# A change to a kernel

A Trainium2 kernel in raw Bass. Each change is traced through the code before it is run; then its result is given, and at the end why.

## The inputs

From the reference program:

~~~python
kernel_name = 'mk_flamingo_gated_d2_seqx_r2_d0c4ad'
~~~

The reference program's inputs, by name, type and shape:

~~~text
x: float32 [4, 1024, 1024]
ctx_2048: float32 [4, 1024, 1024]
g_xattn: float32 [2]
g_ffn: float32 [2]
L0_ffn_weight: float32 [1024, 1024]
L0_ffn_norm_weight: float32 [1024]
L1_ffn_router_w: float32 [1024, 8]
L1_ffn_Wa: float32 [8, 1024, 128]
L1_ffn_Wb: float32 [8, 128, 1024]
~~~

## The kernel

This version passes the check below. Parts that the changes do not touch are left out, as marked.

~~~python
from contextlib import ExitStack
import concourse.bass as bass
from concourse import mybir
P = 128
B, S, D = 4, 1024, 1024
TILES = B * S // P
PER_BATCH = S // P
KB = D // P
HALF = 512
E, RANK = 8, 128
HEAD_ROWS = 128
FP8_MAX, ACT_EPS, W_EPS = 448.0, 1e-4, 1e-6
LN_EPS, RMS_EPS = 1e-5, 1e-6
QP, SCALE_EPS = 127.0, 1e-5
NORM_EPS = 1e-12
AMP = 256.0
W_AMP = 2.0 ** 15
PROB_AMP = 1024.0
HID_SHRINK = 2.0 ** -12
ROUND_INT = 1.5 * 2.0 ** 23
ROUND_FP8 = 1.5 * 2.0 ** 20
STEP_FP8 = 2.0 ** 20
FP8_MIN_NORMAL = 2.0 ** -6
EXP_MASK = 0x7F80
SPLIT7 = 2.0 ** 17 + 1.0
TINY = 1e-17
F32, F16, BF16 = mybir.dt.float32, mybir.dt.float16, mybir.dt.bfloat16
U32, U16 = mybir.dt.uint32, mybir.dt.uint16
ALU = mybir.AluOpType
ACT = mybir.ActivationFunctionType
AX = mybir.AxisListType
ds = bass.ds
FIRST, LAST = -10, TILES + 1
C_ABS, C_ROUND, C_FILL, C_MAX = 10, 9, 8, 19
PREP = 24
X_RING, C_RING = 7, 12
# ... lines 37 to 42 stand in the diff
X_EARLY = 2
PREP_TILES = (25, 26, 27)
FILL = 2.0 ** 8
class Signal:
    def __init__(self, sem, per):
        self.sem, self.per = sem, per
    def at(self, tile, k=None, shift=0):
        return tile * self.per + (self.per * shift + (self.per if k is None else k))
def flamingo_two_layers(nc, x, ctx_in, g_xattn, g_ffn, w0, gamma, router_w, wa, wb, out):
    x_rows = x.rearrange("b s d -> (b s) d")
    c_rows = ctx_in.rearrange("b s d -> (b s) d")
    c_columns = ctx_in.rearrange("b (s r) (k q) -> b k s r q", s=GROUPS, k=KB)
    c_sets = ctx_in.rearrange("b (s r) (k q) -> b r s k q", s=GROUPS, k=KB)
    o_rows = out.rearrange("b s d -> (b s) d")
    x1_rows = nc.dram_tensor("x1_scratch", (B * S, D), F32, kind="Internal").ap()
    def rows(t, tile):
        return t[ds(tile * P, P), :]
    with ExitStack() as stack:
        def sb(name, shape, dt=F32):
            return stack.enter_context(nc.sbuf_tensor(name, shape, dt))
        def signal(name, per=1):
            return Signal(stack.enter_context(nc.semaphore(name)), per)
        def signals(name, n, per=1):
            return [signal(f"{name}{i}", per) for i in range(n)]
        tern = sb("tern", [P, KB, D], F16)
        wa_both = sb("wa_both", [P, 2, KB, D], F16)
        wa_hi, wa_lo = wa_both[:, 0], wa_both[:, 1]
        wb_hi, wb_lo = sb("wb_hi", [P, E, D], F16), sb("wb_lo", [P, E, D], F16)
        probs = sb("probs", [P, 2 * KB * D], F16)
        arena = [None, None] + [sb(f"arena{i}", [P, KB * D], F16) for i in range(2, 4)]
        slot = [sb(f"slot{i}", [P, D]) for i in range(14)]
        gamma_b = sb("gamma_b", [P, D])
        rw_hl = sb("rw_hl", [P, KB, 2 * E], F16)
        gate_in, gate = sb("gate_in", [P, 4]), sb("gate", [P, 4])
        neg_half, neg_one = sb("neg_half", [P, TILES]), sb("neg_one", [P, 1])
        half_pow = sb("half_pow", [P, 2])
        head_tab = sb("head_tab", [P, TILES, 3])
        row_tab = sb("row_tab", [P, TILES, 2])
        row_ab = sb("row_ab", [P, TILES])
# ... lines 82 to 122 left out
        BK = PER_BATCH * KB
        own_block, csafe = slot[13][:, HALF:HALF + BK], slot[13][:, HALF + BK:HALF + 2 * BK]
        cjunk = slot[13][:, HALF + 2 * BK:HALF + 3 * BK]
        cam = slot[13][:, HALF + 3 * BK:HALF + 3 * BK + 2 * PER_BATCH].rearrange("p (b i) -> p b i", b=2)
        diag = slot[13][:, D - 2 * P:D].bitcast(F16).rearrange("p (b n) -> p b n", b=2)
        cham, crh, cbm, crb = small(PER_BATCH), small(PER_BATCH), small(), small()
# ... lines 129 to 136 left out
        ea, ec, eden, erec = (small(TILES) for i in range(4))
# ... lines 138 to 178 left out
        cf_d, cf_k, cf_diag, cf_tab = signal("cf_d", 12), signal("cf_k", 2), signal("cf_diag", 2), signal("cf_tab", 4)
        c_a, c_s, c_u, c_q = (signal(f"c_{n}") for n in ("a", "s", "u", "q"))
        c_fill, c_out = signal("c_fill", 2), signal("c_out", 2)
# ... lines 182 to 186 left out
        mm1, e_x1, x1_out, e_st, e_sq, e_max = (signal("mm1"), signal("e_x1"), signal("x1_out", 16), signal("e_st"),
                                                signal("e_sq"), signal("e_max"))
        st_in, st_red = signals("st_in", 2, 16), signal("st_red")
        s0_in, s0_red, gamma_in = signal("s0_in", 16), signal("s0_red"), signal("gamma_in", 16)
        wf_dve, wf_pe, wf_pool = signal("wf_dve"), signal("wf_pe"), signal("wf_pool")
        wf_root = signal("wf_root")
        wp_in, w_n, w_clip, w_tern, w_turned = (signals("wp_in", 2, 48), signal("w_n"), signal("w_clip"), signal("w_tern"),
                                                signal("w_turned", 16))
        w_hi_set, w_lo_set = signal("w_hi_set", 2), signal("w_lo_set", 2)
        g_pool, g_dve, g_pe, go = signal("g_pool"), signal("g_dve"), signal("g_pe"), signal("go")
        xa_in, s2_y, s2_qt, s2_mm, s2_x2 = (signals("xa_in", 3, 16), signal("s2_y", 3), signal("s2_qt", 16),
                                            signal("s2_mm"), signal("s2_x2"))
        l3_st, l3_p, l3_t, l3_hi, l3_lo = (signal("l3_st", 3), signal("l3_p", 3), signal("l3_t"), signal("l3_hi"),
                                           signal("l3_lo"))
        kx_in, k_hi, k_lo, k_turned = signal("kx_in", 16), signal("k_hi"), signal("k_lo"), signal("k_turned", 16)
        s_sc, s_mx, s_nb, s_exp, s_ri = (signal("s_sc", 8), signal("s_mx", 8), signal("s_nb", 8),
                                         signal("s_exp", 8), signal("s_ri", 16))
        s_ph, s_pl, s_pv, s_x3 = signal("s_ph", 8), signal("s_pl", 8), signal("s_pv", 2), signal("s_x3", 2)
        s_pt = signal("s_pt0", 16 * KB // 2), signal("s_pt1", 16 * KB // 2)
        l4_st, l4_p, l4_n, l4_t, l4_hi, l4_lo = (signal("l4_st", 3), signal("l4_p", 3), signal("l4_n", 4),
                                                 signal("l4_t"), signal("l4_hi"), signal("l4_lo"))
        m_turned, r_mm, r_d, r_exp, r_comb = (signal("m_turned", 16), signal("r_mm"), signal("r_d", 11),
                                              signal("r_exp"), signal("r_comb", 2))
        h_mm, h_s, h_hi, h_lo, h_turned = (signal("h_mm", 2), signal("h_s", 2), signal("h_hi", 2), signal("h_lo", 2),
                                           signal("h_turned", 16))
        h_part = signals("h_part", 2, 32)
        o_mm, o_x4, o_out = signal("o_mm", 2), signal("o_x4", 2), signal("o_out", 16)
        block = stack.enter_context(nc.Block())
        def weight_tile(kind, r):
            if kind == 0:
                return w0[ds(r * P, P), :]
            if kind == 1:
                return wa[:, ds(r * P, P), :].rearrange("e k r -> k e r")
            return wb[ds(r, 1), :, :].rearrange("e r n -> (e r) n")
        def weight_slot(t, kind):
            return t.rearrange("p (e r) -> p e r", e=E) if kind == 1 else t
        def after(eng, sig, tile, k=None):
            if tile >= 0:
                eng.wait_ge(sig.sem, sig.at(tile, k))
# ... lines 226 to 232 stand in the diff
            return start <= m < TILES
        def load_c_rows(eng, m, r):
            b, i = divmod(m, PER_BATCH)
            ring = c_in[m % C_RING]
            eng.dma_start(C[m % C_RING][:, r * P:(r + 1) * P], c_sets[b, i * CHUNK + r]).then_inc(ring.sem, 16)
        def load_c_columns(eng, m, count, k, sig):
            b, i = divmod(m, PER_BATCH)
            at = m % C_RING
            if at == C_RING - 1:
                ring, first = slot[4][:], 0
            else:
                ring, first = (tern, wb_hi, wb_lo)[at // 4][:].rearrange("p e n -> p (e n)").bitcast(F32), at % 4
            dst = ring[k::KB, first * D:(first + count) * D].rearrange("p (r q) -> p r q", q=P)
            src = c_columns[b, k][:, i * CHUNK:(i + count) * CHUNK]
            eng.dma_start(dst, src).then_inc(sig.sem, 16)
        def c_loaded(eng, m):
            for g, (first, count) in enumerate(C_GROUPS):
                if first <= m < first + count:
                    eng.wait_ge(c0_in[g].sem, c0_in[g].at(0))
                    return
            if C_PAIRS.get(m, 1) == 0:
                m -= 1
            earlier = [k for k in range(C_RING, m) if k % C_RING == m % C_RING and C_PAIRS.get(k, 1)]
            eng.wait_ge(c_in[m % C_RING].sem, c_in[m % C_RING].at(len(earlier)))
        @block.sync
        def _(sp):
            def load_c(m):
                count = C_PAIRS.get(m, 1)
                if count == 0:
                    return
                after(sp, c_q, m + count - 1 - C_RING)
                if count == 2:
                    for k in range(KB):
                        load_c_columns(sp, m, count, k, c_in[m % C_RING])
                else:
                    for r in range(CHUNK):
                        load_c_rows(sp, m, r)
            for n in range(X_EARLY):
                sp.dma_start(XP[n], rows(x_rows, n)).then_inc(x_in[n].sem, 16)
# ... lines 272 to 280 left out
                if n >= X_RING:
                    sp.wait_ge(x1_out.sem, x1_out.at(n - X_RING))
                    sp.wait_ge(e_sq.sem, e_sq.at(n - X_RING))
                sp.dma_start(XP[n % X_RING], rows(x_rows, n)).then_inc(x_in[n % 2].sem, 16)
            def load_stat(t):
                kind, r = divmod(t, KB)
                after(sp, st_red, t - 2)
                sp.dma_start(weight_slot(WST[t % 2][:], kind + 1), weight_tile(kind + 1, r)).then_inc(st_in[t % 2].sem, 16)
            def load_sum(t):
                if t == 0:
                    sp.wait_ge(gsq.sem, 1)
                after(sp, s0_red, t - 1)
                if t < KB:
                    sp.dma_start(gamma_b[:], weight_tile(0, t)).then_inc(s0_in.sem, 16)
                else:
                    sp.dma_start(gamma_b[:], gamma.partition_broadcast(P)).then_inc(gamma_in.sem, 16)
            def load_prep(r):
                if r < 2:
                    sp.wait_ge(st_red.sem, st_red.at(2 * KB - 1))
                    sp.wait_ge(c_q.sem, c_q.at(TILES - 1))
                else:
                    sp.wait_ge(w_lo_set.sem, w_lo_set.at(r - 2))
                    sp.wait_ge(w_tern.sem, w_tern.at(r - 2))
                if r == KB // 2 + 1:
                    sp.wait_ge(x1_out.sem, x1_out.at(PREP_TILES[-1]))
                    sp.wait_ge(e_sq.sem, e_sq.at(PREP_TILES[-1]))
                for kind in range(3):
                    sp.dma_start(weight_slot(raw(kind, r), kind), weight_tile(kind, r)).then_inc(wp_in[r % 2].sem, 16)
            def turn_x(n):
                sp.wait_ge(x_hi.sem, x_hi.at(n))
                sp.wait_ge(x_lo.sem, x_lo.at(n))
                after(sp, mm1, n - 2)
                for i in range(2):
                    sp.dma_start_transpose(blocks(XT[n % 2][i]), XHL[n % 2][i]).then_inc(x_turned[n % 2].sem, 16)
            def turn_w0(r):
                sp.wait_ge(w_tern.sem, w_tern.at(r))
                sp.dma_start_transpose(tern[:, :, r * P:(r + 1) * P], W0T).then_inc(w_turned.sem, 16)
            def store_x1(n):
                sp.wait_ge(e_x1.sem, e_x1.at(n))
# ... lines 320 to 327 stand in the diff
                if is_c(j + C_MAX + 1, C_RING):
# ... lines 329 to 334 stand in the diff
                    turn_w0(j - PREP)
                if is_x(j - 1):
                    store_x1(j - 1)
                if SUM_FROM - 1 <= j < SUM_FROM + KB:
                    load_sum(j - SUM_FROM + 1)
                for r in range(KB):
                    late = 1 if r % 2 and r > KB // 2 else 2
                    if j == PREP - late + r:
                        load_prep(r)
            sp.wait_ge(x1_out.sem, x1_out.at(TILES - 1))
            for n in range(3):
                sp.dma_start(X2[n][:], rows(x1_rows, n)).then_inc(xa_in[n].sem, 16)
            sp.wait_ge(w_lo_set.sem, w_lo_set.at(KB - 1))
            sp.dma_start(KX[:], rows(c_rows, 0)).then_inc(kx_in.sem, 16)
            sp.wait_ge(go.sem, 1)
            def load_k(n):
                after(sp, k_lo, n - 1)
                sp.dma_start(KX[:], rows(c_rows, n)).then_inc(kx_in.sem, 16)
            def load_x1(n):
                if n >= 3:
                    sp.wait_ge(s_x3.sem, s_x3.at(n - 3))
                sp.dma_start(X2[n % 3][:], rows(x1_rows, n)).then_inc(xa_in[n % 3].sem, 16)
            def store_last(h):
                cols = slice(h * HALF, (h + 1) * HALF)
                sp.wait_ge(o_x4.sem, o_x4.at(TILES - 1, h + 1))
                sp.dma_start(rows(o_rows, TILES - 1)[:, cols], X3[(TILES - 1) % 2][:, cols]).then_inc(o_out.sem, 16)
            def turn_hidden_half(n, h):
                sp.wait_ge(h_hi.sem, h_hi.at(n, h + 1))
                sp.wait_ge(h_lo.sem, h_lo.at(n, h + 1))
                after(sp, o_mm, n - 1)
                for part in range(2):
                    first = part * KB + h * KB // 2
                    sp.dma_start_transpose(blocks(HT)[:, first:first + KB // 2], T42[:, first * P:(first + KB // 2) * P])\
                      .then_inc(h_part[h].sem, 16)
            def store_out(n):
                sp.wait_ge(o_x4.sem, o_x4.at(n))
                sp.dma_start(rows(o_rows, n), X3[n % 2]).then_inc(o_out.sem, 16)
            def turn_quantised(n):
                sp.wait_ge(s2_y.sem, s2_y.at(n))
# ... lines 374 to 397 left out
            for n in range(-2, TILES + 2):
# ... lines 399 to 415 left out
                if before and n - 2 < TILES - 1:
# ... lines 417 to 426 left out
            for h in range(2):
                turn_hidden_half(TILES - 1, h)
            for h in range(2):
                store_last(h)
            sp.wait_ge(o_out.sem, o_out.at(TILES))
        @block.gpsimd
        def _(pool):
# ... lines 434 to 463 left out
            def c_tables(b):
                heads = slice(b * PER_BATCH, (b + 1) * PER_BATCH)
                pool.wait_ge(cf_d.sem, cf_d.at(b, 8))
# ... lines 467 to 495 left out
            for n in range(X_EARLY):
                x_rstd(n)
            for n in range(X_EARLY):
                x_round(n)
            for n in range(X_EARLY):
                x_low(n)
            for j in range(FIRST, LAST + 1):
                if is_c(j + C_ROUND):
                    c_round(j + C_ROUND)
                if is_x(j + 4) and j + 4 >= X_EARLY:
                    x_rstd(j + 4)
                if is_x(j + 2) and j + 2 >= X_EARLY:
# ... lines 508 to 512 left out
                if j in TABLE_STEPS:
                    c_tables((j + C_ABS) // PER_BATCH)
# ... lines 515 to 518 left out
                if j == TILES - 1:
                    row_norms(0, 0, TILES - 2)
            row_norms(1, TILES - 2, 2)
# ... lines 522 to 551 left out
            for n in range(-1, TILES + 1):
# ... lines 553 to 580 left out
        def _(act):
# ... lines 582 to 602 left out
            def c_abs(m):
                b, i = divmod(m, PER_BATCH)
                if i == 0:
                    act.wait_ge(cf_k.sem, cf_k.at(b))
                after(act, c_q, m - 2)
                act.activation(CSTEP[m % 2], C[m % C_RING], ACT.Abs, scale=cstep[:, b % 2:b % 2 + 1]).then_inc(c_a.sem, 1)
            def c_evict(m, half):
                b, i = divmod(m, PER_BATCH)
                act.wait_ge(c_fill.sem, c_fill.at(m, half + 1))
                if i == 0:
                    after(act, mm1, (b - 1) * PER_BATCH - 1)
                r = i * CHUNK + half * HALF_CHUNK
                act.activation(w_out[b % 2][:, :, :, r:r + HALF_CHUNK], filled, ACT.Identity, scale=1.0 / FILL)\
                   .then_inc(c_out.sem, 1)
            def x1_square(n):
                act.wait_ge(e_st.sem, e_st.at(n))
                after(act, e_max, n - 1)
                act.activation(SQ, XP[n % X_RING], ACT.Square, bias=row_tab[:, n, 0:1],
                               accum_out=row_tab[:, n, 1:2]).then_inc(e_sq.sem, 1)
            def weight_high(r):
                act.wait_ge(wp_in[r % 2].sem, wp_in[r % 2].at(r // 2))
                if r >= KB // 2:
                    act.wait_ge(w_lo_set.sem, w_lo_set.at(KB // 2 - 1))
                act.activation(raw(0, r), raw(0, r), ACT.Identity, scale=winv[:]).then_inc(w_n.sem, 1)
                act.activation(wa_hi[:, r, :], raw(1, r), ACT.Identity, scale=wamp[:, 0:1]).then_inc(w_hi_set.sem, 1)
                act.activation(wb_hi[:, r, :], raw(2, r), ACT.Identity, scale=wamp[:, 1:2]).then_inc(w_hi_set.sem, 1)
            def weight_stat(t):
                act.wait_ge(st_in[t % 2].sem, st_in[t % 2].at(t // 2))
                act.activation(WST[t % 2][:], WST[t % 2][:], ACT.Square, accum_out=wst[:, KB + t:KB + t + 1])\
                   .then_inc(st_red.sem, 1)
            for n in range(X_EARLY):
                centre(n)
            for n in range(X_EARLY):
                x_scale(n)
            for n in range(X_EARLY):
                x_high(n)
            for j in range(FIRST, LAST + 1):
                if j == -5:
                    act.wait_ge(const_in.sem, 48)
                    act.activation(gate[:], gate_in[:], ACT.Tanh).then_inc(gates.sem, 1)
                    act.activation(GSQ[:], gamma_b[:], ACT.Square).then_inc(gsq.sem, 1)
                if j == PREP:
# ... lines 645 to 651 stand in the diff
                if is_x(j + 2) and j + 2 >= X_EARLY:
                    x_scale(j + 2)
                if is_c(j + C_FILL):
                    c_evict(j + C_FILL, 0)
                if is_x(j + 4) and j + 4 >= X_EARLY:
                    centre(j + 4)
                if is_c(j + C_FILL):
# ... lines 659 to 665 stand in the diff
                if is_x(j - 1):
                    x1_square(j - 1)
            act.wait_ge(go.sem, 1)
            def key_high(n):
                act.wait_ge(kx_in.sem, kx_in.at(n))
                act.activation(KHL[n % 2][0], KX[:], ACT.Identity, scale=head_tab[:, n, 0:1]).then_inc(k_hi.sem, 1)
            def exp(n, c):
                act.wait_ge(s_mx.sem, s_mx.at(n, c + 1))
                act.activation(nbias[c % 2][:], nmx[c % 2][:], ACT.Identity, scale=head_tab[:, n, 1:2]).then_inc(s_nb.sem, 1)
                act.wait_ge(s_nb.sem, s_nb.at(n, c + 1))
                if c >= 2:
                    act.wait_ge(s_pl.sem, s_pl.at(n, c - 1))
                else:
                    after(act, s_pl, n - 1, KB - 1 + c)
                act.activation(PF[c % 2], sc[:, c % 2, :], ACT.Exp, bias=nbias[c % 2][:], scale=head_tab[:, n, 1:2],
                               accum_out=rsum[c % 2][:]).then_inc(s_exp.sem, 1)
            def prob_high(n, c):
                act.wait_ge(s_ri.sem, s_ri.at(n, 2 * c + 2))
                chunks = s_pt[c % 2]
                if n > 0 or c >= 2:
                    act.wait_ge(chunks.sem, chunks.at(n, 16 * (c // 2)))
                act.activation(PH[c % 2], PF[c % 2], ACT.Identity, scale=rinv[c % 2][:]).then_inc(s_ph.sem, 1)
            def query_full(n):
                act.wait_ge(l3_p.sem, l3_p.at(n))
                after(act, s2_y, n)
                act.activation(T3[:], X2[n % 3][:], ACT.Identity, bias=nb3[:], scale=rs3[:]).then_inc(l3_t.sem, 1)
            def query_high(n):
                act.wait_ge(l3_t.sem, l3_t.at(n))
                after(act, s_sc, n - 2)
                act.copy(QHL[n % 2][0], T3[:]).then_inc(l3_hi.sem, 1)
            def rows_full(n):
                act.wait_ge(l4_p.sem, l4_p.at(n))
                act.activation(T4[:], X3[n % 2], ACT.Identity, bias=nb4[:], scale=rs4[:]).then_inc(l4_t.sem, 1)
            def rows_high(n):
                act.wait_ge(l4_t.sem, l4_t.at(n))
                after(act, h_turned, n - 1)
                act.copy(T4HL[0], T4[:]).then_inc(l4_hi.sem, 1)
            def router_exp(n):
                act.wait_ge(r_d.sem, r_d.at(n, 5))
# ... lines 705 to 710 left out
            for n in range(-1, TILES + 1):
# ... lines 712 to 714 left out
                if nxt:
                    key_high(n + 1)
                if cur:
                    prob_high(n, 0)
                    exp(n, 1)
                if nxt:
                    query_full(n + 1)
                if cur:
                    prob_high(n, 1)
                if nxt:
                    query_high(n + 1)
                if cur:
                    exp(n, 2)
                if prev:
                    rows_full(n - 1)
                    rows_high(n - 1)
                if cur:
                    prob_high(n, 2)
                    exp(n, 3)
                    prob_high(n, 3)
                    exp(n, 4)
                if prev:
                    router_exp(n - 1)
                if cur:
                    prob_high(n, 4)
                if prev:
                    hidden_high(n - 1, 0)
                if cur:
                    exp(n, 5)
                    prob_high(n, 5)
                    exp(n, 6)
                if prev:
                    hidden_high(n - 1, 1)
                if cur:
                    prob_high(n, 6)
                    exp(n, 7)
                    prob_high(n, 7)
        @block.tensor
        def _(pe):
# ... lines 754 to 760 stand in the diff
                if half == 0:
                    pe.wait_ge(c_q.sem, c_q.at(m))
# ... lines 763 to 770 stand in the diff
                        pe.wait_ge(wf_dve.sem, 10)
                else:
                    pe.wait_ge(c_out.sem, c_out.at(m, 1))
                for i in range(HALF_CHUNK):
                    r = half * HALF_CHUNK + i
                    mm = pe.matmul(fills[:, 2 * i * P:2 * (i + 1) * P], CQ[m % 2][:, r * P:(r + 1) * P], diag[:, b % 2, :],
                                   start=True, stop=True)
                mm.then_inc(c_fill.sem, 1)
            def product(j, ks):
                w = j // PER_BATCH % 2
                hi, lo = XT[j % 2]
                for k in ks:
                    cols = slice(k * P, (k + 1) * P)
                    for lhs, rhs, start, stop in ((hi, w_hi[w], k == 0, False), (hi, w_lo[w], False, False),
                                                  (lo, w_hi[w], False, k == KB - 1)):
                        for h in range(2):
                            mm = pe.matmul(sc[:, j % 2, h * HALF:(h + 1) * HALF], lhs[:, cols],
                                           rhs[:, k, h * HALF:(h + 1) * HALF], start=start, stop=stop)
                return mm
            c_spread_max(0)
            for j in range(FIRST, TILES):
                if is_c(j + C_FILL):
                    fill(j + C_FILL, 0)
                if is_x(j):
                    if j % PER_BATCH == 0:
                        pe.wait_ge(c_out.sem, c_out.at(j + PER_BATCH - 1))
                    pe.wait_ge(x_turned[j % 2].sem, x_turned[j % 2].at(j // 2))
                    after(pe, e_x1, j - 2)
                    product(j, range(KB // 2))
                if is_c(j + C_FILL):
# ... lines 801 to 808 stand in the diff
                    pe.wait_ge(c_out.sem, c_out.at(j + C_FILL))
                    pe.transpose(w_turn, wfin[:], ident).then_inc(wf_pe.sem, 1)
                if j == PREP - 2:
                    pe.wait_ge(wf_dve.sem, 8)
                    pe.wait_ge(c_out.sem, c_out.at(j + C_FILL))
                    pe.transpose(w_spread, wide[0:4, :], ident[0:4, 0:4]).then_inc(wf_pe.sem, 1)
            pe.wait_ge(g_dve.sem, 3)
            pe.transpose(g_turn, gmax[:], ident).then_inc(g_pe.sem, 1)
            pe.wait_ge(g_dve.sem, 5)
            pe.transpose(g_spread, wide[0:1, :], ident[0:1, 0:1]).then_inc(g_pe.sem, 1)
            pe.wait_ge(go.sem, 1)
            def three_pass_half(a, h, l_hi, l_lo, r_hi, r_lo, ks=range(KB)):
                cols = slice(h * HALF, (h + 1) * HALF)
                for k in ks:
                    lhs_hi, lhs_lo = l_hi[:, k * P:(k + 1) * P], l_lo[:, k * P:(k + 1) * P]
                    pe.matmul(accs[:, a, :], lhs_hi, r_hi[:, k, cols], start=k == 0, stop=False)
                    pe.matmul(accs[:, a, :], lhs_hi, r_lo[:, k, cols], start=False, stop=False)
                    mm = pe.matmul(accs[:, a, :], lhs_lo, r_hi[:, k, cols], start=False, stop=k == KB - 1)
                return mm
            def scores(n, c):
                if c == 0:
                    pe.wait_ge(l3_hi.sem, l3_hi.at(n))
                    pe.wait_ge(l3_lo.sem, l3_lo.at(n))
                    pe.wait_ge(k_hi.sem, k_hi.at(n))
                    pe.wait_ge(k_lo.sem, k_lo.at(n))
                if c >= 2:
                    pe.wait_ge(s_exp.sem, s_exp.at(n, c - 1))
                else:
                    after(pe, s_exp, n - 1, KB - 1 + c)
                q, k = QHL[n % 2], KHL[n % 2]
                for i, j, start, stop in ((0, 0, True, False), (0, 1, False, False), (1, 0, False, True)):
                    for h in range(2):
                        mm = pe.matmul(sc[:, c % 2, h * HALF:(h + 1) * HALF], q[i][:, c * P:(c + 1) * P],
                                       k[j][:, h * HALF:(h + 1) * HALF], start=start, stop=stop)
                mm.then_inc(s_sc.sem, 1)
            def values(n, h, ks):
                if ks[0] == 0:
                    for chunks in s_pt:
                        pe.wait_ge(chunks.sem, chunks.at(n, 32 * (h + 1)))
# ... lines 848 to 869 left out
            def router(n):
                pe.wait_ge(m_turned.sem, m_turned.at(n))
                after(pe, s2_x2, min(n + 2, TILES - 1))
# ... lines 873 to 887 left out
            def output(n, h, ks):
                if ks[0] == 0:
# ... lines 890 to 892 left out
                    else:
                        after(pe, s2_x2, min(n + 3, TILES - 1))
# ... lines 895 to 902 left out
            for n in range(-1, TILES + 1):
# ... lines 904 to 937 left out
            pe.wait_ge(h_s.sem, h_s.at(TILES - 1, 1))
            output_last(0, early)
            pe.wait_ge(o_x4.sem, o_x4.at(TILES - 2))
# ... lines 941 to 945 left out
        def _(dve):
# ... lines 947 to 970 left out
            def c_add(m):
                b, i = divmod(m, PER_BATCH)
# ... lines 973 to 1015 left out
            def c_max(m):
                b, i = divmod(m, PER_BATCH)
# ... lines 1018 to 1020 left out
            def c_widest(b):
                dve.wait_ge(ca_max.sem, ca_max.at(PER_BATCH * (b + 1) - 1))
# ... lines 1023 to 1026 left out
            def c_factors(b):
                i = b % 2
                dve.wait_ge(cf_spread.sem, cf_spread.at(b))
                after(dve, cf_tab, b - 1)
                dve.tensor_reduce(csafe.rearrange("p (n k) -> p n k", k=KB),
                                  c_spread.rearrange("p (n h k) -> p n k h", h=2, k=KB), AX.X, ALU.max).then_inc(cf_d.sem, 1)
                dve.wait_ge(cf_d.sem, cf_d.at(b, 1))
                dve.tensor_scalar(csafe, csafe, W_EPS, None, ALU.max).then_inc(cf_d.sem, 1)
                dve.wait_ge(cf_d.sem, cf_d.at(b, 2))
                dve.tensor_tensor_reduce(out=cjunk, in0=csafe, in1=own_block, scale=1.0, scalar=0.0, op0=ALU.mult,
                                         op1=ALU.max, accum_out=cown[:]).then_inc(cf_d.sem, 1)
                dve.wait_ge(cf_d.sem, cf_d.at(b, 3))
                dve.reciprocal(crec[:], cown[:]).then_inc(cf_d.sem, 1)
                dve.wait_ge(cf_d.sem, cf_d.at(b, 4))
                dve.tensor_scalar(crk[:, i:i + 1], crec[:], FP8_MAX, None, ALU.mult).then_inc(cf_k.sem, 1)
                dve.tensor_scalar(cstep[:, i:i + 1], crec[:], FP8_MAX * STEP_FP8, None, ALU.mult).then_inc(cf_k.sem, 1)
                dve.tensor_reduce(cham[:], csafe.rearrange("p (n k) -> p n k", k=KB), AX.X, ALU.max).then_inc(cf_d.sem, 1)
                dve.tensor_reduce(cbm[:], csafe, AX.X, ALU.max).then_inc(cf_d.sem, 1)
                dve.wait_ge(cf_d.sem, cf_d.at(b, 6))
                dve.reciprocal(crh[:], cham[:]).then_inc(cf_d.sem, 1)
                dve.reciprocal(crb[:], cbm[:]).then_inc(cf_d.sem, 1)
                dve.wait_ge(cf_d.sem, cf_d.at(b, 8))
                dve.tensor_scalar(cdq[:], cown[:], crb[:], W_AMP / FP8_MAX, ALU.mult, ALU.mult).then_inc(cf_d.sem, 1)
                dve.wait_ge(cf_d.sem, cf_d.at(b, 9))
                dve.scalar_tensor_tensor(out=ct2[:], in0=cdq[:], scalar=SPLIT7, in1=cdq[:], op0=ALU.mult,
                                         op1=ALU.subtract).then_inc(cf_d.sem, 1)
                dve.wait_ge(cf_d.sem, cf_d.at(b, 10))
                dve.scalar_tensor_tensor(out=cdh[:], in0=cdq[:], scalar=SPLIT7, in1=ct2[:], op0=ALU.mult,
                                         op1=ALU.subtract).then_inc(cf_d.sem, 1)
                dve.wait_ge(cf_d.sem, cf_d.at(b, 11))
                dve.tensor_tensor(cdl[:], cdq[:], cdh[:], ALU.subtract).then_inc(cf_d.sem, 1)
                dve.wait_ge(cf_d.sem, cf_d.at(b, 12))
                turned = ident.rearrange("p (s k) -> p k s", k=KB)
                after(dve, c_fill, (b - 1) * PER_BATCH - 1)
                for part, col in enumerate((cdh, cdl)):
                    dve.tensor_scalar(diag[:, i, part * P:(part + 1) * P].rearrange("p (k s) -> p k s", k=KB), turned,
                                      col[:], FILL, ALU.mult, ALU.mult).then_inc(cf_diag.sem, 1)
                dve.wait_ge(cf_diag.sem, cf_diag.at(b))
            def finish_x1(n):
                b, i = n // PER_BATCH, n % 2
                dve.wait_ge(mm1.sem, mm1.at(n))
                if n % PER_BATCH == 0:
# ... lines 1069 to 1104 left out
                dve.reciprocal(winvs[:], wam[:]).then_inc(wf_dve.sem, 1)
            def router_split():
                dve.wait_ge(wf_pool.sem, 5)
                dve.tensor_scalar(rw_hl[:, :, 0:E], rw_raw, wamp[:, 2:3], None, ALU.mult).then_inc(wf_dve.sem, 1)
                dve.wait_ge(wf_dve.sem, 11)
                dve.scalar_tensor_tensor(out=rw_hl[:, :, E:2 * E], in0=rw_raw, scalar=wamp[:, 2:3],
                                         in1=rw_hl[:, :, 0:E], op0=ALU.mult, op1=ALU.subtract).then_inc(wf_dve.sem, 1)
            def ternary_round(r):
                dve.wait_ge(w_n.sem, w_n.at(r))
                w = raw(0, r)
                dve.tensor_scalar(w, w, 1.0, -1.0, ALU.min, ALU.max).then_inc(w_clip.sem, 1)
                dve.wait_ge(w_clip.sem, w_clip.at(r))
                after(dve, w_turned, r - 1)
                dve.tensor_scalar(W0T, w, ROUND_INT, ROUND_INT, ALU.add, ALU.subtract).then_inc(w_tern.sem, 1)
            def weight_low(r):
                dve.wait_ge(w_hi_set.sem, w_hi_set.at(r))
                for kind, t, hi, col in ((1, wa_lo, wa_hi, 0), (2, wb_lo, wb_hi, 1)):
                    dve.scalar_tensor_tensor(out=t[:, r, :], in0=raw(kind, r), scalar=wamp[:, col:col + 1], in1=hi[:, r, :],
                                             op0=ALU.mult, op1=ALU.subtract).then_inc(w_lo_set.sem, 1)
            dve.wait_ge(ids.sem, 4)
            dve.tensor_reduce(own_block.rearrange("p (n k) -> p n k", k=KB),
                              ident.rearrange("p (n h k) -> p n k h", h=2, k=KB), AX.X, ALU.max).then_inc(blocked.sem, 1)
            for n in range(X_EARLY):
                x_stats(n)
            for n in range(X_EARLY):
                x_max(n)
                x_safe(n)
                x_recip(n)
                x_factor(n)
                for part in range(3):
                    x_split(n, part)
            for n in range(X_EARLY):
                x_mask(n)
                x_step(n)
                x_add(n)
            for m in range(PER_BATCH):
                c_max(m)
            dve.wait_ge(blocked.sem, 1)
            c_widest(0)
# ... lines 1144 to 1150 stand in the diff
                if j == PREP - 1:
                    weight_factors()
                if j == PREP:
                    router_split()
                if next_x:
                    x_safe(j + 2)
                if is_c(j + C_ROUND):
                    c_step(j + C_ROUND)
                if next_x:
                    x_recip(j + 2)
                    x_split(j + 2, 0)
                    x_factor(j + 2)
                    x_split(j + 2, 1)
                if is_c(j + C_ROUND):
                    c_add(j + C_ROUND)
                if next_x:
                    x_split(j + 2, 2)
                if PREP < j <= PREP + KB:
                    ternary_round(j - PREP - 1)
# ... lines 1170 to 1175 stand in the diff
                    x1_max(j - 2)
                if next_x:
                    x_mask(j + 2)
                    x_step(j + 2)
                    x_add(j + 2)
                if is_x(j - 1):
                    finish_x1(j - 1)
                if is_x(j + 3) and j + 3 >= X_EARLY:
                    x_max(j + 3)
                for m in maxima_of(j):
                    c_max(m)
                if SUM_FROM <= j < SUM_FROM + KB:
                    weight_sum(j - SUM_FROM)
                if j + 1 in TABLE_STEPS:
                    c_widest((j + 1 + C_ABS) // PER_BATCH)
                if j == STAT_STEPS - 1:
                    weight_sums()
            dve.tensor_scalar(eden[:], row_tab[:, :, 1], (1.0 + RMS_EPS) / D, RMS_EPS * LN_EPS, ALU.mult,
                              ALU.add).then_inc(g_dve.sem, 1)
            dve.wait_ge(g_dve.sem, 1)
            dve.reciprocal(erec[:], eden[:]).then_inc(g_dve.sem, 1)
            dve.wait_ge(g_dve.sem, 2)
            dve.wait_ge(e_max.sem, e_max.at(TILES - 1))
            dve.tensor_tensor_reduce(out=eden[:], in0=row_ab[:], in1=erec[:], scale=1.0, scalar=0.0, op0=ALU.mult,
                                     op1=ALU.max, accum_out=gmax[:]).then_inc(g_dve.sem, 1)
            dve.wait_ge(g_pe.sem, 1)
            dve.tensor_reduce(gone[0:1, :], g_turn, AX.X, ALU.max).then_inc(g_dve.sem, 1)
            dve.wait_ge(g_pool.sem, 5)
            dve.tensor_scalar(wide[0:1, :], ones[0:1, :], groot[0:1, :], None, ALU.mult).then_inc(g_dve.sem, 1)
            dve.wait_ge(g_pe.sem, 2)
            dve.tensor_scalar(gsc[:], g_spread, SCALE_EPS, None, ALU.max).then_inc(g_dve.sem, 1)
            dve.wait_ge(g_dve.sem, 6)
            dve.reciprocal(ginv[:], gsc[:]).then_inc(g_dve.sem, 1)
            dve.wait_ge(g_dve.sem, 7)
            dve.tensor_scalar(gq[:], ginv[:], QP, None, ALU.mult).then_inc(g_dve.sem, 1)
            dve.wait_ge(g_dve.sem, 8)
            dve.tensor_scalar(row_tab[:, :, 1], ec[:], gq[:], None, ALU.mult).then_inc(g_dve.sem, 1)
            dve.tensor_scalar(c2col[:], gsc[:], wgate[:], None, ALU.mult).then_inc(g_dve.sem, 1)
            dve.wait_ge(g_dve.sem, 10)
# ... lines 1215 to 1217 left out
            dve.wait_ge(x1_out.sem, x1_out.at(TILES - 1))
# ... lines 1219 to 1265 left out
            def route(n):
                k = [0]
                def step(ins):
# ... lines 1269 to 1273 left out
                step(dve.tensor_copy(lg0[:], accs[:, ACC_R, E:2 * E]))
                step(dve.tensor_tensor(lg1[:], accs[:, ACC_R, 0:E], lg0[:], ALU.add))
                step(dve.tensor_scalar(lgt[:], lg1[:], n4[:], rcol[:], ALU.mult, ALU.mult))
                step(dve.max(top8[:], lgt[:]))
                step(dve.tensor_scalar(lneg[:], top8[:, 0:1], -1.0, None, ALU.mult))
                step(dve.max_index(place[:], top8[:], lgt[:]))
                step(dve.tensor_copy(placef[:], place[:]))
                step(dve.tensor_scalar(lone[:], experts[:], placef[:, 0:1], None, ALU.is_equal))
                step(dve.scalar_tensor_tensor(out=lmask[:], in0=experts[:], scalar=placef[:, 1:2], in1=lone[:],
                                              op0=ALU.is_equal, op1=ALU.add))
                dve.wait_ge(r_exp.sem, r_exp.at(n))
                step(dve.tensor_tensor(lpick[:], lexp[:], lmask[:], ALU.mult))
                step(dve.tensor_reduce(lsum[:], lpick[:], AX.X, ALU.add))
# ... lines 1287 to 1301 left out
            def finish_x4(n, h):
# ... lines 1303 to 1305 left out
                bank = ((ACC_O0, ACC_O1) if n < TILES - 1 else (ACC_H0, ACC_O1))[h]
                dve.scalar_tensor_tensor(out=x[:, cols], in0=accs[:, bank, :], scalar=ocol[:], in1=x[:, cols],
                                         op0=ALU.mult, op1=ALU.add).then_inc(o_x4.sem, 1)
            for n in range(-2, TILES + 2):
# ... lines 1310 to 1385 left out
~~~

## The check

Each version is built for the chip and then run in the instruction-level simulator with its race detector on. The run must end, and the outputs must be finite and agree with the reference within bounds. A version can fail by a data race, a semaphore race, a deadlock, NaN or inf, wrong values, a read of memory that it has not written, or a refusal by the build. The simulator fills memory that was never written with NaN and refuses most reads of bytes that still belong to an earlier tile.

## Change 1, to the kernel above

~~~diff
--- before.py
+++ after.py
@@ -37,6 +37,8 @@
 GROUPS, GROUP_ROWS, CHUNK = 16, 64, 8
 HALF_CHUNK = CHUNK // 2
 TABLE_STEPS = tuple(PER_BATCH * b - C_ABS for b in range(1, B))
+SPREAD_STEPS = {-2: 1, PER_BATCH * 2 - C_ABS - 1: 2, PER_BATCH * 3 - C_ABS - 1: 3}
+EARLY_MAX = {8: -10, 9: -9, 10: -8, 11: -7, 12: -6, 13: -5, 14: -4, 15: -3, 16: -2, 17: -1}
 C_GROUPS = ((0, 4), (4, 2), (6, 2), (8, 3), (11, 1))
 C_PAIRS = {12: 2, 13: 0, 14: 2, 15: 0}
 STAT_STEPS, SUM_FROM = 21, 13
@@ -226,7 +228,7 @@
         def is_x(n):
             return 0 <= n < TILES
         def maxima_of(j):
-            return [m for m in range(PER_BATCH, TILES) if j == (m - C_MAX + 1 if m < 2 * PER_BATCH else m - C_MAX)]
+            return [m for m in range(PER_BATCH, TILES) if j == EARLY_MAX.get(m, m - C_MAX)]
         def stats_of(j):
             return [t for t in range(2 * KB) if t * STAT_STEPS // (2 * KB) == j]
         def is_c(m, start=0):
@@ -320,8 +322,6 @@
                 sp.dma_start(rows(x1_rows, n), XP[n % X_RING]).then_inc(x1_out.sem, 16)
             load_x(2)
             load_x(3)
-            for n in range(X_EARLY):
-                turn_x(n)
             for j in range(FIRST, LAST + 1):
                 if is_x(j + 5) and j + 5 > 3:
                     load_x(j + 5)
@@ -329,6 +329,9 @@
                     load_c(j + C_MAX + 1)
                 for t in stats_of(j + 1):
                     load_stat(t)
+                if j == -5:
+                    for n in range(X_EARLY):
+                        turn_x(n)
                 if is_x(j + 1) and j + 1 >= X_EARLY:
                     turn_x(j + 1)
                 if PREP <= j < PREP + KB:
@@ -645,7 +648,7 @@
                     act.wait_ge(wf_pool.sem, 5)
                     act.wait_ge(mm1.sem, mm1.at(PREP - 1))
                     act.wait_ge(c_q.sem, c_q.at(TILES - 1))
-                if j < 0 and is_c(j + C_ABS):
+                if j < -2 and is_c(j + C_ABS):
                     c_abs(j + C_ABS)
                 if is_x(j + 1) and j + 1 >= X_EARLY:
                     x_high(j + 1)
@@ -659,7 +662,7 @@
                     c_evict(j + C_FILL, 1)
                 for t in stats_of(j):
                     weight_stat(t)
-                if j >= 0 and is_c(j + C_ABS):
+                if j >= -2 and is_c(j + C_ABS):
                     c_abs(j + C_ABS)
                 if PREP <= j < PREP + KB:
                     weight_high(j - PREP)
@@ -754,7 +757,9 @@
             pe.wait_ge(ids.sem, 4)
             def c_spread_max(b):
                 pe.wait_ge(cf_wide.sem, cf_wide.at(b))
-                after(pe, c_out, PER_BATCH * b - C_ABS - 1 + C_FILL)
+                if b > 0:
+                    step = [j for j, batch in SPREAD_STEPS.items() if batch == b][0]
+                    pe.wait_ge(c_out.sem, c_out.at(step + C_FILL))
                 pe.transpose(c_spread, wide, ident).then_inc(cf_spread.sem, 1)
             def fill(m, half):
                 b, i = divmod(m, PER_BATCH)
@@ -763,8 +768,8 @@
                     after(pe, c_out, m - 1)
                     if i == 0:
                         pe.wait_ge(cf_diag.sem, cf_diag.at(b))
-                    if m - C_FILL in TABLE_STEPS:
-                        pe.wait_ge(cf_d.sem, cf_d.at((m - C_FILL + C_ABS) // PER_BATCH, 1))
+                    if m - C_FILL - 1 in SPREAD_STEPS:
+                        pe.wait_ge(cf_d.sem, cf_d.at(SPREAD_STEPS[m - C_FILL - 1], 1))
                     if m - C_FILL == PREP - 2:
                         pe.wait_ge(wf_dve.sem, 6)
                     if m - C_FILL == PREP - 1:
@@ -801,8 +806,8 @@
                     fill(j + C_FILL, 1)
                 if is_x(j):
                     product(j, range(KB // 2, KB)).then_inc(mm1.sem, 1)
-                if j + 1 in TABLE_STEPS:
-                    c_spread_max((j + 1 + C_ABS) // PER_BATCH)
+                if j in SPREAD_STEPS:
+                    c_spread_max(SPREAD_STEPS[j])
                 if j == PREP - 3:
                     pe.wait_ge(wf_dve.sem, 4)
                     pe.wait_ge(wf_root.sem, 1)
@@ -1144,7 +1149,7 @@
             c_factors(0)
             for j in range(FIRST, LAST + 1):
                 next_x = is_x(j + 2) and j + 2 >= X_EARLY
-                if j in TABLE_STEPS:
+                if j in TABLE_STEPS[1:]:
                     c_factors((j + C_ABS) // PER_BATCH)
                 if j == PREP - 2:
                     weight_widest()
@@ -1170,6 +1175,8 @@
                     weight_low(j - PREP - 1)
                 if is_x(j + 4) and j + 4 >= X_EARLY:
                     x_stats(j + 4)
+                if j == TABLE_STEPS[0]:
+                    c_factors(1)
                 if is_x(j - 2):
                     if j == 2:
                         dve.wait_ge(gsq.sem, 1)
~~~

### Trace

1. The hunks in order.
- Constants: P=128, TILES=32, PER_BATCH=8, so TABLE_STEPS=(-2, 6, 14). New SPREAD_STEPS={-2:1, 5:2, 13:3} and EARLY_MAX for m 8..17.
- `maxima_of`: changes the DVE step of some `c_max(m)` (C ring, `cam`, `ca_max`).
- SP: `turn_x(0)` and `turn_x(1)` leave the place before the loop and go to j == -5 (XHL, XT, `x_turned`).
- ACT, two hunks: `c_abs` moves to the end of the step for j=-2 and j=-1 (CSTEP, `c_a`, `cf_k`, `c_q`).
- PE `c_spread_max`: the `c_out` wait now comes from SPREAD_STEPS (`c_spread` in PSUM, `wide`, `cf_spread`).
- PE `fill`: the `cf_d` wait now belongs to the fill after a spread step.
- PE loop: the spread call is keyed by SPREAD_STEPS.
- DVE, two hunks: `c_factors(1)` goes from the head of j=-2 to after `x_stats` in j=-2.

2. Maxima. Before, m=8..15 gave j=m-18=-10..-3, m=16 gave -3, m=17 gave -2, m=18 gave -1. Now 8..15 keep -10..-3, 16 gives -2, 17 gives -1, and 18 falls to 18-19=-1. Step -1 issues 17 then 18, in list order. The last is 31 at j=12. Every m in 8..31 occurs exactly once and in rising order, and all steps are at or above FIRST=-10. Does `c_widest(1)` at DVE j=-3 still find its count? It waits `ca_max.at(15)`. Tiles 0..7 run in the prologue and 8..15 by j=-3, with `for m in maxima_of(j)` standing before `c_widest`. The increment lines of `c_max` are left out, but tile 15 was already the last tile of that wait, so a later tile 16 removes nothing it needs.

3. Is `cam` or a C slot disturbed by the later maxima? Batch 2 uses parity 0 and `c_widest(1)` concerns batch 1, parity 1. Tile 16 sits in ring slot 4, and tile 28 is its next owner: `after(sp, c_q, m + count - 1 - C_RING)` waits for c_q(16). Batch 2 needs `c_factors(2)` before `c_abs(16)`, and that follows `c_widest(2)`, which needs the maxima through 23. So `c_max(16)` precedes c_q(16). Tile 17 closes the same way.

4. SP turns. For j=-10 and -9, m=10 and 11 are below C_RING. At j=-8 the pair 12,13 waits c_q(1); at j=-6 the pair 14,15 waits c_q(3); the turns follow at j=-5, after a `load_c(15)` that returns at once. Can c_q(1) or c_q(3) need `x_turned`? The waits of `c_round`, `c_step` and `c_add` are left out. Printed `c_abs` waits only `cf_k` and `c_q`. The first readers of XT are PE products at j=0. On ACT the first rewrite of XHL[0] is `x_high(2)`, at j=1, while c_round(3) is at pool j=-6. By the printed call order nothing needs the turns before c_q(3).

5. Is the turn itself safe later? It still waits `x_hi` and `x_lo`, whose producers are in the ACT and pool prologues. PE still waits `x_turned[j % 2].at(j // 2)`. `turn_x(2)` comes at j=1, after both, so the per-parity semaphore order is unchanged. The printed transposes are all issued from `sp`. The Trainium skill's DMA page warns of silent corruption between different transposing streams; moving these two within SP creates no second stream. Ordinary DMAs beside a transpose need nothing by that page. No new overlap follows from printed lines.

6. PE spread of batch 1. Old: j=-3, waiting c_out(5), with fill(6) waiting for the reader. New at j=-2: fill(6,0), fill(6,1), then `c_spread_max(1)` with step=-2 and `pe.wait_ge(c_out.sem, c_out.at(6))`, which is 14. ACT performs `c_evict(6,0)` and `c_evict(6,1)` in its j=-2, so both reads of the fill banks are done before the transpose writes. `wide` is ready through cf_wide(1).

7. The reader of `c_spread`. DVE waits `cf_spread.at(1)`, then its first reduce raises cf_d to 12+1=13. The next fill is m=7: 7-8-1=-2 is in SPREAD_STEPS, so PE waits cf_d.at(1,1)=13 before fill(7,0). A PE write against the DVE read, which the PSUM page makes a bank collision, is thus ordered. Product 0 comes later still on PE. For batch 2, m=14 gives 5 and waits cf_d.at(2,1); for batch 3, m=22 gives 13. The old test hit m=14 and 22 too. The c_out waits are 13 and 21, equal to the old 16-11+8 and 24-11+8. For b=0 the old index was -3, so no wait existed; the new `if b > 0` keeps that.

8. Is there a cycle at j=-2? `c_spread_max(1)` needs c_evict(6,1). Had `c_abs(8)` stayed at the head of ACT j=-2, it would wait cf_k(1) from `c_factors(1)`, which waits the spread: a cycle. The changed conditions `j < -2` and `j >= -2` put c_abs(8) after both evictions. The order is evict(6,1), spread(1), factors(1), c_abs(8). Each `c_abs` tile is still issued once: m=0..7 at the head for j=-10..-3, m=8 onward at the tail.

9. DVE side of that cycle. Before `c_factors(1)` in j=-2, DVE issues `c_step(7)`, `c_add(7)` and `x_stats(2)`. c_abs(7) is in ACT j=-3, so it does not wait on the moved call. Fill(6) needs c_q(6), with c_add(6) in DVE j=-3 and c_round(6) in pool j=-3. `centre(2)` on ACT stands before c_abs(8); if it needs x_stats(2), that precedes c_factors(1), and if x_stats(2) needs centre(2), that precedes c_abs(8). Either direction closes.

10. Pool side. `c_tables(1)` in j=-2 waits cf_d.at(1,8). Printed before it are c_round(7) and x_rstd(2); their DVE partners c_add(7) and x_stats(2) precede the new place of c_factors(1). In turn c_factors(1) waits cf_tab(0), from the first table, and c_fill with index -1, which is no wait. So pool can block there without holding DVE back.

11. After the factors. ACT c_abs(8) waits cf_k(1) and c_q(6); c_abs(9) at the end of j=-1 waits c_q(7), which pool issues before c_tables(1). ACT j=-1 first evicts tile 7, whose fill waits cf_d=13, c_out(6) and c_q(7), none behind c_abs(9). DVE c_step(8) is at j=-1, after `c_factors(1)` has written crk. Fill(8,0) at j=0 waits cf_diag(1). Its c_q(8) comes from pool j=-1, fed by c_abs(8) at ACT j=-2.

12. Do the calls remain one per batch? `TABLE_STEPS[1:]` gives batches 2 and 3 at j=6 and 14; `TABLE_STEPS[0]` gives batch 1 once; batch 0 is in the prologue. `wide` is next rewritten by c_widest(2) at j=5, after DVE waited cf_spread(1), so its read by PE is complete. No operand shape or memory is new.

13. Weighing. The riskiest new access is the transpose into `c_spread` between fill 6 and fill 7. It is closed before by `c_out.at(step + C_FILL)` and after by `cf_d.at(SPREAD_STEPS[m - C_FILL - 1], 1)`. The riskiest wait chain, eviction to spread to factors to `c_abs(8)`, is acyclic in printed order. What remains is unseen waits in the left-out helpers. The forecast is a pass.

Verdict before the run: it passes the check (chance of passing: 88 in 100).

### Result

The version passed the check. It also gave the right result on a Trainium2 chip.

## Why change 1 passed

A near version deadlocked:

~~~text
DeadlockException: Deadlock detected!
simulate(): machine quiescent with 14 timeline(s) still parked — deadlock:
  Core 0: ACT waits for DVE, DVE waits for PE, PE waits for ACT.
  Core 0: ACT is stuck at I-4583 (Activation, kernel.py:595): x_st (Sem138) is 8 and must be >= 11. DVE I-18640 (BNStats, kernel.py:953) would add 1, but comes 19 instructions after I-18610, where DVE is stuck; 119 more instructions would add to it.
  Core 0: DVE is stuck at I-18610 (EventSemaphore, just before kernel.py:1036): cf_spread (Sem125) is 1 and must be >= 2. PE I-8421 (Matmult, kernel.p
~~~

From that version to this one:

~~~diff
--- before.py
+++ after.py
@@ -1169,6 +1169,4 @@
                 if is_c(j + C_ROUND):
                     c_add(j + C_ROUND)
-                if j == TABLE_STEPS[0]:
-                    c_factors(1)
                 if next_x:
                     x_split(j + 2, 2)
@@ -1178,4 +1176,6 @@
                 if is_x(j + 4) and j + 4 >= X_EARLY:
                     x_stats(j + 4)
+                if j == TABLE_STEPS[0]:
+                    c_factors(1)
                 if is_x(j - 2):
                     if j == 2:
~~~

The tightest place is step j=-2. `c_factors(1)` waits on DVE for `cf_spread`. PE raises it only after `pe.wait_ge(c_out.sem, c_out.at(step + C_FILL))`, which is `c_out` >= 14 and so needs `c_evict(6, 1)`. On ACT, `centre(2)` stands between `c_evict(6, 0)` and `c_evict(6, 1)`.

The near version placed `c_factors(1)` before `x_split(j + 2, 2)` and `x_stats(j + 4)`. Its message closes the cycle: ACT is stuck with `x_st` at 8 needing 11, DVE sits at I-18610 with `cf_spread` at 1 needing 2, and the BNStats that would help, I-18640, comes 19 instructions later. That instruction is likely in `x_stats(2)` and the ACT one likely in `centre(2)`; both bodies are left out.

In this version `x_stats(2)` is issued first, so `centre(2)` and then `c_evict(6, 1)` can proceed and the spread follows. `c_abs(8)`, which waits `cf_k.at(1)`, now stands behind both evictions. The wait `cf_d` >= 13 before fill 7 keeps PE from overwriting `c_spread` while DVE reads it.

The deciding rule comes from the code and the message: an engine's program must not put a wait ahead of an instruction on which that wait depends through other engines.

The trace in hindsight. The forecast was right. Steps 8 and 9 decided it: step 8 built the chain from eviction to `c_abs(8)`, and step 9 placed `x_stats(2)` before `c_factors(1)`. Step 8's order leaves out `centre(2)`, to which the near run points as the link. Steps 4, 9 and 11 rested on left-out bodies: what the rounding helpers wait for, which way `x_stats` and `centre` depend, and which engine raises `c_q`. The pass settles that these waits do not deadlock in this version; the near message shows that ACT needs the `x_st` counts from DVE. The clean race-detector run also leaves no conflict found from the later turns.

To carry over. When a blocking call is moved within one engine's step, follow its wait through the other engines and list every instruction ahead of the one that satisfies it. Any such instruction fed by the moved call's own engine must get its input before the call.
